# A change to a kernel

A Trainium2 kernel in raw Bass. Each change is traced through the code before it is run; then its result is given, and at the end why.

## The inputs

From the reference program:

~~~python
kernel_name = 'mk_adaln_d1_jaxref_r8_9aa6c8'
~~~

The reference program's inputs, by name, type and shape:

~~~text
L0_attn_u: float32 [4, 512, 256]
L0_attn_W_in: float32 [4640, 256]
L0_attn_conv_w: float32 [4352, 1, 4]
L0_attn_conv_b: float32 [4352]
L0_attn_z_bias: float32 [256]
L0_attn_D: float32 [32]
L0_attn_W_out: float32 [256, 256]
L0_ffn_W1: float32 [1024, 256]
L0_ffn_W2: float32 [256, 1024]
L0_ffn_W3: float32 [1024, 256]
L0_c: float32 [4, 256]
L0_wmod: float32 [256, 1536]
~~~

## The kernel

This version passes the check below. Parts that the changes do not touch are left out, as marked.

~~~python
from contextlib import ExitStack
import concourse.bass as bass
from concourse import mybir
F32 = mybir.dt.float32
F32R = mybir.dt.float32r
BF16 = mybir.dt.bfloat16
ALU = mybir.AluOpType
ACT = mybir.ActivationFunctionType
P = 128
B, L, D = 4, 512, 256
NH, HD, NS = 32, 8, 64
HID = 1024
TAPS = 4
KT = D // P
CH = L // P
TT = B * CH
JH = 4
NG = NH // JH
GT = 4
GC = JH * HD
NM = HID // P
BANK = 512
EPS = 1e-5
SLOTS = 2
PROJ_BANK = [0, 1, 4, 5]
V0 = [0, 3, 5]
NV = 6
def adaln_ssm_ffn_kernel(nc, u, w_bc, w_x, w_a, w_z, conv, d_rows, z_bias, w_out, w13, w2, c_t, wmod,
                         consts, out, sums_d):
    with ExitStack() as ctx:
        def sb(name, shape, dt, where=ctx):
            return where.enter_context(nc.sbuf_tensor(name, shape, dt))
        def sem(name):
            return ctx.enter_context(nc.semaphore(name))
        ps = ctx.enter_context(nc.psum_tensor("ps", [P, 8, BANK], F32))
        ht_hi = sb("ht_hi", [P, KT, B * L], F32R)
        ht_lo = sb("ht_lo", [P, KT, B * L], F32R)
# ... lines 38 to 45 left out
        gates = sb("gates", [P, B, 2, D], F32)
        shift = sb("shift", [P, 2, KT, B], F32)
        scale1 = sb("scale1", [P, 2, KT, B], F32)
        stats = sb("stats", [P, CH, 6], F32)
        meanvar = sb("meanvar", [P, CH, 2], F32)
        vareps = sb("vareps", [P, CH], F32)
        rstd = sb("rstd", [P, CH], F32)
        minus_half = sb("minus_half", [P, CH], F32)
        stage = sb("stage", [P, 2 * NM * D], F32)
        reg_a = ExitStack()
        wmod_sb = sb("wmod_sb", [P, KT, 6 * D], F32, reg_a)
        u_sb = sb("u_sb", [P, TT, D], F32, reg_a)
        xn = sb("xn", [P, 2, CH, D], F32, reg_a)
        wx_raw = sb("wx_raw", [P, 2, KT, P], F32, reg_a)
        wx_hi = sb("wx_hi", [P, 2, KT, P], F32R, reg_a)
        wx_lo = sb("wx_lo", [P, 2, KT, P], F32R, reg_a)
        h32 = sb("h32", [P, KT, L], F32, reg_a)
        reg_a.close()
        w13_hi = sb("w13_hi", [P, NM, 2, KT, P], F32R)
        w13_lo = sb("w13_lo", [P, NM, 2, KT, P], F32R)
        w2_hi = sb("w2_hi", [P, NM, D], F32R)
        w2_lo = sb("w2_lo", [P, NM, D], F32R)
        reg_b = ExitStack()
        c_sb = sb("c_sb", [P, KT, B], F32, reg_b)
        c_exp = sb("c_exp", [P, KT, B], F32, reg_b)
        c_silu = sb("c_silu", [P, KT, B], F32, reg_b)
        p_tok = sb("p_tok", [P, TT, NH], F32, reg_b)
        e_tok = sb("e_tok", [P, TT, NH], F32, reg_b)
        dec = sb("dec", [P, NV, B, NH], F32, reg_b)
        sums = sb("sums", [P, JH, L], F32, reg_b)
        conv_sb = sb("conv_sb", [P, NG * GT + 2, TAPS + 1], F32, reg_b)
        d_sb = sb("d_sb", [P, NH], F32, reg_b)
        wg_raw = sb("wg_raw", [P, GT, KT, P], F32, reg_b)
        wg_hi = sb("wg_hi", [P, GT, KT, P], F32R, reg_b)
        wg_lo = sb("wg_lo", [P, GT, KT, P], F32R, reg_b)
        cw_act = sb("cw_act", [P, GT, 2], F32, reg_b)
        cw_dve = sb("cw_dve", [P, GT, 3], F32, reg_b)
        p_slot = sb("p_slot", [P, TT, JH], F32, reg_b)
        acc = sb("acc", [P, 2, GT, L], F32, reg_b)
        decay = sb("decay", [P, JH, L], F32, reg_b)
        reg_c = ExitStack()
        c_rows = sb("c_rows", [P, KT, B, P], F32, reg_c)
        a_abs = sb("a_abs", [P, TT * NH], F32, reg_c)
        a_exp = sb("a_exp", [P, TT * NH], F32, reg_c)
        sums_t = sb("sums_t", [P, L], F32, reg_c)
        wa_raw = sb("wa_raw", [P, KT, NH], F32, reg_c)
        wa_hi = sb("wa_hi", [P, KT, NH], F32R, reg_c)
        wa_lo = sb("wa_lo", [P, KT, NH], F32R, reg_c)
        sp_a = sb("sp_a", [P, B, CH, NH], F32, reg_c)
        reg_c.close()
        mix = sb("mix", [P, JH, L], F32, reg_b)
        b_tok = sb("b_tok", [P, 2, 3 * P], F32, reg_b)
        yt_sb = sb("yt_sb", [2 * GC, L], F32, reg_b)
        xds = sb("xds", [P, 2, NV, GC], F32, reg_b)
        st_sb = sb("st_sb", [P, 2, 3, GC], F32, reg_b)
        xs = sb("xs", [P, 2, JH * (P + HD)], F32, reg_b)
        y_off = sb("y_off", [P, 3, GC], F32, reg_b)
        reg_b.close()
        hid_hi = sb("hid_hi", [P, NM, L], F32R)
        yv = sb("yv", [P, CH, D], F32)
        u2 = sb("u2", [P, CH, D], F32)
        sz = sb("sz", [P, KT, L], F32)
        gy = sb("gy", [P, KT, L], F32)
        hid_lo = sb("hid_lo", [P, NM, L], F32R)
        hid = sb("hid", [P, 2, L], F32)
        silu_sb = sb("silu_sb", [P, 2, L], F32)
        xn2 = sb("xn2", [P, CH, D], F32)
        h32b = sb("h32b", [P, KT, L], F32)
        h2_hi = sb("h2_hi", [P, KT, L], F32R)
        h2_lo = sb("h2_lo", [P, KT, L], F32R)
        ga_out = stage[:, 0:4 * D].rearrange("p (n c d) -> p n c d", n=2, c=2)
        gb_out = stage[:, 4 * D:6 * D].rearrange("p (n c d) -> p n c d", n=2, c=1)
        names = """
        ld_c ld_wmod ld_wmod2 ld_u0 ld_u1 ld_u2 ld_u3 ld_cst ld_wx ld_wa ld_conv ld_sum0 ld_sum1 ld_sum2 ld_sum3 st_sums ld_d ld_wg ld_wz ld_zb ld_wo
        ld_w13 ld_w2 ld_res st_out
        c_exp_done c_one c_rec c_silu_done c_rows_done mod_mm mod_ev gate_mm gate_abs gate_sign gate_ev
        bnst bnag eps1 rs half_set xn_done lnT_mm h32_done hhi_done hlo_done wx_split wa_split wz_split
        xp_mm xtap xtaps xT_mm xtok_ev a_mm abs_done aexp_done aln_done sp_done ptok_mm dk_mm
        e_done dec_done p_copy sumsT_mm sumsT_ev st_zero
        wraw_free w_split cwa cwd p_sl pool_waits dve_waits pe_waits proj tap0 taps bt bt_ev diff_done exp_done score mixed state st_copy masked
        xds_done xs_done xd_done inter intra yt_ev y_tok xs_zero yoff_done y_mid y_done
        w13_hi_done w13_split bfly w2_mm w2_hi_done w2_split
        yv_done z_mm yT_mm silu_z gated oproj res_mul x1_done bn2 ag2 eps2 rs2 xn2_done lnT2 h32b_done h2hi_done h2lo_done
        up_mm silu_done hid_done hhi2 hlo2 down_mm out_mul x2_done
        """.split()
        s = {n: sem(n) for n in names}
        block = ctx.enter_context(nc.Block())
        @block.sync
        def _(sp):
            def load(dst, src, name):
                sp.dma_start(dst, src).then_inc(s[name], 16)
            u_b = u.rearrange("(b c p) d -> b p c d", b=B, p=P)
            out_b = out.rearrange("(b c p) d -> b p c d", b=B, p=P)
            load(c_sb[:], c_t, "ld_c")
            load(u_sb[:, 0:CH, :], u_b[0], "ld_u0")
            load(cst[:], consts, "ld_cst")
            load(wmod_sb[:, :, 0:2 * D], wmod[:, :, 0:2 * D], "ld_wmod")
            load(wx_raw[:], w_x, "ld_wx")
            load(u_sb[:, CH:2 * CH, :], u_b[1], "ld_u1")
            load(wa_raw[:], w_a, "ld_wa")
            load(u_sb[:, 2 * CH:3 * CH, :], u_b[2], "ld_u2")
            load(conv_sb[:], conv, "ld_conv")
            load(u_sb[:, 3 * CH:, :], u_b[3], "ld_u3")
            load(wg_raw[:], w_bc[0], "ld_wg")
            load(wmod_sb[:, :, 2 * D:], wmod[:, :, 2 * D:], "ld_wmod2")
            load(d_sb[:], d_rows, "ld_d")
            load(wz_raw[:], w_z, "ld_wz")
            load(zb_sb[:], z_bias, "ld_zb")
            load(wo_sb[:], w_out, "ld_wo")
            load(stage[:], w13, "ld_w13")
            sp.wait_ge(s["sumsT_ev"], 1)
            for c in range(CH):
                sp.dma_start(sums_d.rearrange("(b h) (c l) -> c h b l", b=B, c=CH)[c],
                             sums_t[c * NH:(c + 1) * NH, :].rearrange("h (b l) -> h b l", b=B)).then_inc(s["st_sums"], 16)
            sp.wait_ge(s["st_sums"], 16 * CH)
            def load_sums(g, b, first=False):
                q = g * B + b
                for j in range(JH):
                    if not first:
                        sp.wait_ge(s["diff_done"], 4 * q + j - 3)
                    row = sums_d[bass.ds(b * NH + g * JH + j, 1), :]
                    sp.dma_start(sums[:, j, :], row.to_broadcast([P, L])).then_inc(s[f"ld_sum{j}"], 16)
            def load_group(g):
                sp.wait_ge(s["w_split"], g * (2 * GT))
                sp.dma_start(wg_raw[:], w_bc[bass.ds(g, 1)].rearrange("a p t k m -> p (a t) k m")).then_inc(s["ld_wg"], 16)
# ... lines 171 to 199 left out
        def _(pe):
            mm = nc.tensor.matmul
            def split_mm(o, w_hi, w_lo, x_hi, x_lo, first, last):
                mm(o, w_hi, x_hi, start=first, stop=False)
                mm(o, w_hi, x_lo, start=False, stop=False)
                return mm(o, w_lo, x_hi, start=False, stop=last)
            def modulation(kinds, bank):
                pe.wait_ge(s["c_silu_done"], 1)
                for k, kind in enumerate(kinds):
                    for m in range(KT):
                        o = ps[:, bank, (2 * k + m) * B:(2 * k + m + 1) * B]
                        for kt in range(KT):
                            i = mm(o, wmod_sb[:, kt, kind * D + m * P:kind * D + (m + 1) * P], c_silu[:, kt, :],
                                   start=(kt == 0), stop=(kt == KT - 1))
                i.then_inc(s["mod_mm"], 1)
            def norm_transposes(b):
                pe.wait_ge(s["xn_done"], CH * (b + 1))
                if b:
                    pe.wait_ge(s["h32_done"], KT * b)
                for c in range(CH):
                    for kt in range(KT):
                        i = nc.tensor.transpose(ps[:, 2 + kt, c * P:(c + 1) * P],
                                                xn[:, b % 2, c, kt * P:(kt + 1) * P], ident)
                i.then_inc(s["lnT_mm"], 1)
            def gate_rows(b):
                if b < 2:
                    pe.wait_ge(s["h32_done"], KT * B)
                else:
                    pe.wait_ge(s["gate_ev"], b - 1)
                for k, kind in enumerate((2, 5)):
                    for kt in range(KT):
                        i = mm(ps[:, 2 + b % 2, k * D:(k + 1) * D], c_rows[:, kt, b, :],
                               wmod_sb[:, kt, kind * D:(kind + 1) * D], start=(kt == 0), stop=(kt == KT - 1))
                i.then_inc(s["gate_mm"], 1)
            def x_project(b):
                pe.wait_ge(s["hlo_done"], KT * (b + 1))
                for xt in range(2):
                    n = 2 * b + xt
                    if n >= 2:
                        pe.wait_ge(s["xtaps"], 3 * (n - 1))
                    for kt in range(KT):
                        i = split_mm(ps[:, xt, :], wx_hi[:, xt, kt, :], wx_lo[:, xt, kt, :],
                                     ht_hi[:, kt, b * L:(b + 1) * L], ht_lo[:, kt, b * L:(b + 1) * L],
                                     kt == 0, kt == KT - 1)
                    i.then_inc(s["xp_mm"], 1)
            def a_project(b):
                for c in range(CH):
                    t = b * CH + c
                    for kt in range(KT):
                        i = split_mm(ps[:, 6, t * NH:(t + 1) * NH],
                                     ht_hi[:, kt, t * P:(t + 1) * P], ht_lo[:, kt, t * P:(t + 1) * P],
                                     wa_hi[:, kt, :], wa_lo[:, kt, :], kt == 0, kt == KT - 1)
                if b == B - 1:
                    i.then_inc(s["a_mm"], 1)
            def x_transposes(b):
                for xt in range(2):
                    n = 2 * b + xt
                    pe.wait_ge(s["xtaps"], 3 * (n + 1))
                    if n >= 2:
                        pe.wait_ge(s["xtok_ev"], n - 1)
                    for c in range(CH):
                        i = nc.tensor.transpose(ps[:, 4 + xt, c * P:(c + 1) * P],
                                                acc[:, n // GT, n % GT, c * P:(c + 1) * P], ident)
                    i.then_inc(s["xT_mm"], 1)
            def proj(g, b, t):
                n = (g * B + b) * GT + t
                if not (isinstance(g, int) and g == 0 and b == 0):
                    pe.wait_ge(s["taps"], (n - GT + 1) * 3)
                if b == 0:
                    pe.wait_ge(s["w_split"], (g * GT + t) * 2 + 2)
                for kt in range(KT):
                    i = split_mm(ps[:, PROJ_BANK[t], :], wg_hi[:, t, kt, :], wg_lo[:, t, kt, :],
                                 ht_hi[:, kt, b * L:(b + 1) * L], ht_lo[:, kt, b * L:(b + 1) * L],
                                 kt == 0, kt == KT - 1)
                i.then_inc(s["proj"], 1)
            pe.wait_ge(s["ld_cst"], 16)
            norm_transposes(0)
            pe.wait_ge(s["ld_wmod"], 16)
            modulation((0, 1), 0)
            pe.wait_ge(s["mod_ev"], 2)
            pe.wait_ge(s["wx_split"], 2)
            pe.wait_ge(s["wa_split"], 2)
            for b in range(B):
                if b + 1 < B:
                    norm_transposes(b + 1)
                x_project(b)
                a_project(b)
                if b:
                    x_transposes(b - 1)
            x_transposes(B - 1)
            pe.wait_ge(s["xtaps"], 3 * 2 * B)
            proj(0, 0, 0)
            pe.wait_ge(s["ld_wmod2"], 16)
            modulation((3, 4), 7)
            pe.wait_ge(s["sp_done"], 1)
            pe.wait_ge(s["mod_ev"], 4)
            mm(ps[:, 7, :], triu, sp_a[:].rearrange("p b c h -> p (b c h)"), start=True,
               stop=True).then_inc(s["ptok_mm"], 1)
            pe.wait_ge(s["xtok_ev"], 2 * B)
            for c in range(CH - 1):
                for t in range(CH - 1 - c):
                    v = V0[c] + t
# ... lines 302 to 306 left out
            def b_transposes(q, b, p, first):
                pe.wait_ge(s["taps"], 12 * q + 3 * (p + 1))
                if not first or p:
                    pe.wait_ge(s["bt_ev"], 2 * q + p)
                for c in range(CH - 1):
                    i = nc.tensor.transpose(ps[:, 6, c * P:(c + 1) * P],
                                            acc[:, b % 2, p, c * P:(c + 1) * P], ident)
                i.then_inc(s["bt"], 1)
# ... lines 315 to 328 left out
            def states(q, b):
                pe.wait_ge(s["bt_ev"], 2 * q + 2)
                pe.wait_ge(s["xds_done"], 3 * q + 3)
                for p in range(2):
                    for c in range(CH - 1):
                        n = CH - 1 - c
                        o = ps[:, 6, 3 * P + p * 48 + c * 16:3 * P + (p + 1) * 48]
                        i = mm(o, b_tok[:, p, c * P:(c + 1) * P],
                               xds[:, b % 2, V0[c]:V0[c] + n, 16 * p:16 * (p + 1)],
                               start=(c == 0), stop=(c == CH - 2))
                i.then_inc(s["state"], 1)
            def inter(q, b, first):
                pe.wait_ge(s["st_copy"], 2 * q + 2)
                if not first:
                    pe.wait_ge(s["yoff_done"], q)
                    pe.wait_ge(s["y_mid"], q)
                for c in range(1, CH):
                    for p in range(2):
                        i = mm(ps[GC:2 * GC, 7, c * P:(c + 1) * P], st_sb[:, p, c - 1, :],
                               acc[:, b % 2, 2 + p, c * P:(c + 1) * P], start=(p == 0), stop=(p == 1))
                i.then_inc(s["inter"], 1)
            def intra(q, b):
                pe.wait_ge(s["xs_done"], q + 1)
                pe.wait_ge(s["mixed"], 4 * q + 4)
                for c in range(CH):
                    for j in range(JH):
                        k = j * P + c * GC
                        i = mm(ps[0:GC, 7, c * P:(c + 1) * P], xs[:, b % 2, k:k + GC],
                               mix[:, j, c * P:(c + 1) * P], start=(j == 0), stop=(j == JH - 1))
                i.then_inc(s["intra"], 1)
            def y_transposes(q):
                pe.wait_ge(s["yt_ev"], 2 * q + 2)
                pe.sem_inc(s["pe_waits"], 1)
                for c in range(CH):
                    rows = 2 * GC if c else GC
                    i = nc.tensor.transpose(ps[:, 7, c * 2 * GC:c * 2 * GC + rows],
                                            yt_sb[0:rows, c * P:(c + 1) * P], cst[0:rows, 0, 0:rows])
                i.then_inc(s["y_tok"], 1)
            def w2_transform(n):
                if n < 2:
                    pe.wait_ge(s["taps"], 3 * (NG * B * GT - GT + n + 1))
                else:
                    pe.wait_ge(s["mixed"], NG * B * JH)
                mm(ps[:, n, :], hadamard, stage[:, NM * D + n * BANK:NM * D + (n + 1) * BANK], start=True,
                   stop=True).then_inc(s["w2_mm"], 1)
            def z_project(b, zt):
                if not isinstance(b, int):
                    pe.wait_ge(s["hid_done"], NM * (b - 1))
                elif b == 0:
                    pe.wait_ge(s["w2_split"], zt + 1)
                else:
                    pe.wait_ge(s["silu_z"], zt + 1)
                for kt in range(KT):
                    x0 = ht_hi[:, kt, bass.ds(b * L, L)]
                    x1 = ht_lo[:, kt, bass.ds(b * L, L)]
                    i = split_mm(ps[:, zt, :], wz_hi[:, zt, kt, :], wz_lo[:, zt, kt, :], x0, x1, kt == 0, kt == KT - 1)
                i.then_inc(s["z_mm"], 1)
            def step(g, b, gq=None, gr=None):
# ... lines 387 to 391 left out
                if not project:
                    pe.wait_ge(s["bfly"], 6)
                    pe.wait_ge(s["wz_split"], 2)
                if q is not None:
                    b_transposes(q, bq, 0, first)
# ... lines 397 to 452 left out
            def yT_transposes(b, bank):
                if isinstance(b, int):
                    src = x_tok[:, b * CH:(b + 1) * CH, :]
                    pe.wait_ge(s["y_done"], (NG - 1) * B + b + 1)
                else:
                    src = yv
                    pe.wait_ge(s["yv_done"], b - 1)
                    pe.wait_ge(s["x1_done"], 2 * b)
                for kt in range(KT):
                    for c in range(CH):
                        i = nc.tensor.transpose(ps[:, bank + kt, c * P:(c + 1) * P], src[:, c, kt * P:(kt + 1) * P], ident)
                    i.then_inc(s["yT_mm"], 1)
            def out_project(b, bank):
                pe.wait_ge(s["gated"], KT * (b + 1))
                for c in range(CH):
                    for kt in range(KT):
                        i = mm(ps[:, bank + c // 2, (c % 2) * D:(c % 2 + 1) * D], gy[:, kt, c * P:(c + 1) * P],
                               wo_sb[:, kt, :], start=(kt == 0), stop=(kt == KT - 1))
                    if c % 2:
                        i.then_inc(s["oproj"], 1)
            def norm2_transposes(b):
                pe.wait_ge(s["xn2_done"], CH * (b + 1))
                for kt in range(KT):
                    for c in range(CH):
                        i = nc.tensor.transpose(ps[:, 6 + kt, c * P:(c + 1) * P], xn2[:, c, kt * P:(kt + 1) * P], ident)
                    i.then_inc(s["lnT2"], 1)
# ... lines 479 to 491 left out
            def down(b, c):
                pe.wait_ge(s["out_mul"], b * CH + c + 1)
                for m in range(NM):
                    if c == 0:
                        pe.wait_ge(s["hlo2"], SLOTS + NM * b + m + 1)
                    i = split_mm(ps[:, 4 + c % 2, 0:D], hid_hi[:, m, c * P:(c + 1) * P], hid_lo[:, m, c * P:(c + 1) * P],
                                 w2_hi[:, m, :], w2_lo[:, m, :], m == 0, m == NM - 1)
                i.then_inc(s["down_mm"], 1)
# ... lines 500 to 526 left out
            norm2_transposes(0)
            out_project(1, 2)
            with pe.Fori(0, B - 2) as b:
                ffn_step(b, True, True)
            ffn_step(B - 2, True, False)
            ffn_step(B - 1, False, False)
        @block.scalar
        def _(act):
            af = nc.scalar.activation
            act.wait_ge(s["ld_c"], 16)
            af(c_exp[:], c_sb[:], ACT.Exp, scale=-1.0).then_inc(s["c_exp_done"], 1)
            def h_parts(b):
                act.wait_ge(s["lnT_mm"], b + 1)
                for kt in range(KT):
                    n = KT * b + kt
                    if b:
                        act.wait_ge(s["hlo_done"], n - 1)
                    af(h32[:, kt, :], ps[:, 2 + kt, :], ACT.Identity, bias=shift[:, 0, kt, b:b + 1],
                       scale=scale1[:, 0, kt, b:b + 1]).then_inc(s["h32_done"], 1)
                for kt in range(KT):
                    act.wait_ge(s["h32_done"], KT * b + kt + 1)
                    nc.scalar.copy(ht_hi[:, kt, b * L:(b + 1) * L], h32[:, kt, :]).then_inc(s["hhi_done"], 1)
            def x_tap(b):
                for xt in range(2):
                    n = 2 * b + xt
                    act.wait_ge(s["xp_mm"], n + 1)
                    w = conv_sb[:, NG * GT + xt, :]
                    af(acc[:, n // GT, n % GT, :], ps[:, xt, :], ACT.Identity, bias=w[:, TAPS:TAPS + 1],
                       scale=w[:, TAPS - 1:TAPS]).then_inc(s["xtap"], 1)
            def x_evacuate(b):
                for xt in range(2):
                    n = 2 * b + xt
                    act.wait_ge(s["xT_mm"], n + 1)
                    nc.scalar.copy(x_tok[:, b * CH:(b + 1) * CH, xt * P:(xt + 1) * P],
                                   ps[:, 4 + xt, :].rearrange("p (c m) -> p c m", c=CH)).then_inc(s["xtok_ev"], 1)
            act.wait_ge(s["mod_ev"], 2)
            act.wait_ge(s["ld_conv"], 16)
            h_parts(0)
            for b in range(B):
                if b + 1 < B:
                    h_parts(b + 1)
                x_tap(b)
                if b:
                    x_evacuate(b - 1)
            def gate_size(b):
                act.wait_ge(s["gate_mm"], b + 1)
                af(gates[:, b].rearrange("p k d -> p (k d)"), ps[:, 2 + b % 2, :], ACT.Abs).then_inc(s["gate_abs"], 1)
            act.wait_ge(s["a_mm"], 1)
            af(a_abs[:], ps[:, 6, :], ACT.Abs).then_inc(s["abs_done"], 1)
            act.wait_ge(s["abs_done"], 1)
            af(a_exp[:], a_abs[:], ACT.Exp, scale=-1.0).then_inc(s["aexp_done"], 1)
            act.wait_ge(s["aexp_done"], 1)
            af(a_exp[:], a_exp[:], ACT.Ln, bias=1.0).then_inc(s["aln_done"], 1)
            x_evacuate(B - 1)
            def last_tap(g, b, t):
                n = (g * B + b) * GT + t
                act.wait_ge(s["proj"], n + 1)
                af(acc[:, b % 2, t, :], ps[:, PROJ_BANK[t], :], ACT.Identity, bias=cw_act[:, t, 1:2],
                   scale=cw_act[:, t, 0:1]).then_inc(s["tap0"], 1)
            nc.scalar.copy(cw_act[:], conv_sb[:, 0:GT, TAPS - 1:TAPS + 1]).then_inc(s["cwa"], 1)
            act.wait_ge(s["xT_mm"], 2 * B)
            act.wait_ge(s["cwa"], 1)
            last_tap(0, 0, 0)
            act.wait_ge(s["p_copy"], 1)
            af(e_tok[:].rearrange("p t h -> p (t h)"), ps[:, 7, :], ACT.Exp, scale=-1.0).then_inc(s["e_done"], 1)
            act.wait_ge(s["dk_mm"], 1)
            for k in range(2):
# ... lines 594 to 596 left out
            act.wait_ge(s["sumsT_mm"], 1)
            nc.scalar.copy(sums_t[:], ps[:, 6, :]).then_inc(s["sumsT_ev"], 1)
            def b_evacuate(q, p):
                act.wait_ge(s["bt"], 2 * q + p + 1)
                nc.scalar.copy(b_tok[:, p, :], ps[:, 6, 0:3 * P]).then_inc(s["bt_ev"], 1)
            def decays(q, b, j, first):
                act.wait_ge(s[f"ld_sum{j}"], 16 * (q + 1))
                if not first:
                    act.wait_ge(s["mixed"], 4 * q + j - 3)
                for c in range(CH):
                    i = af(decay[:, j, c * P:(c + 1) * P], sums[:, j, c * P:(c + 1) * P], ACT.Relu,
                           bias=p_slot[:, b * CH + c, j:j + 1])
                i.then_inc(s["diff_done"], 1)
                act.wait_ge(s["diff_done"], 4 * q + j + 1)
                af(decay[:, j, :], decay[:, j, :], ACT.Exp, scale=-1.0).then_inc(s["exp_done"], 1)
            def inter_evacuate(r, start):
                act.wait_ge(s["inter"], r + 1)
                if not start:
                    act.wait_ge(s["y_tok"], r)
                nc.scalar.copy(yt_sb[GC:2 * GC, P:], ps[GC:2 * GC, 7, P:]).then_inc(s["yt_ev"], 1)
            def intra_evacuate(r):
                act.wait_ge(s["intra"], r + 1)
                nc.scalar.copy(yt_sb[0:GC, :], ps[0:GC, 7, :]).then_inc(s["yt_ev"], 1)
            def w2_upper(n):
                act.wait_ge(s["w2_mm"], n + 1)
                nc.scalar.copy(w2_hi[:, 2 * n:2 * n + 2, :].rearrange("p m d -> p (m d)"),
                               ps[:, n, :]).then_inc(s["w2_hi_done"], 1)
            def step(g, b, attend=True, project=True, gq=None, gr=None, first=False):
# ... lines 625 to 627 left out
                if project and b == 0:
                    if attend:
                        act.wait_ge(s["tap0"], g * (GT * B))
                    nc.scalar.copy(cw_act[:], conv_sb[:, bass.ds(g * GT, GT), TAPS - 1:TAPS + 1]).then_inc(s["cwa"], 1)
                if project and b == 1:
                    act.wait_ge(s["exp_done"], g * 4 * B) if not (isinstance(g, int) and g == 0) else None
                    nc.scalar.mul(p_slot[:], p_tok[:, :, bass.ds(g * JH, JH)], -1.0).then_inc(s["p_sl"], 1)
                    act.wait_ge(s["p_sl"], g + 1)
                if attend:
# ... lines 637 to 676 left out
            def silu_gate(b):
                for zt in range(2):
                    act.wait_ge(s["z_mm"], 2 * b + zt + 1)
                    if not (isinstance(b, int) and b == 0):
                        act.wait_ge(s["gated"], KT * (b - 1) + zt + 1)
                    af(sz[:, zt, :], ps[:, zt, :], ACT.Silu, bias=zb_sb[:, zt:zt + 1]).then_inc(s["silu_z"], 1)
            def h2_parts(b):
                for kt in range(KT):
                    act.wait_ge(s["lnT2"], KT * b + kt + 1)
                    af(h32b[:, kt, :], ps[:, 6 + kt, :], ACT.Identity, bias=shift[:, 1, kt, bass.ds(b, 1)],
                       scale=scale1[:, 1, kt, bass.ds(b, 1)]).then_inc(s["h32b_done"], 1)
                for kt in range(KT):
                    act.wait_ge(s["h32b_done"], KT * b + kt + 1)
                    nc.scalar.copy(h2_hi[:, kt, :], h32b[:, kt, :]).then_inc(s["h2hi_done"], 1)
            def hidden(b):
                for m in range(NM):
                    n = b * NM + m
                    act.wait_ge(s["up_mm"], n + 1)
                    af(silu_sb[:, m % 2, :], ps[:, m % 2, :], ACT.Silu).then_inc(s["silu_done"], 1)
                    act.wait_ge(s["hid_done"], n + 1)
                    nc.scalar.copy(hid_hi[:, m, :], hid[:, m % 2, :]).then_inc(s["hhi2"], 1)
            act.wait_ge(s["ld_zb"], 16)
            inter_evacuate(NG * B - 1, False)
# ... lines 700 to 713 left out
        def _(dve):
# ... lines 715 to 719 left out
            dve.wait_ge(s["c_one"], 1)
            nc.vector.reciprocal(c_exp[:], c_exp[:]).then_inc(s["c_rec"], 1)
            dve.wait_ge(s["c_rec"], 1)
            tt(c_silu[:], c_sb[:], c_exp[:], ALU.mult).then_inc(s["c_silu_done"], 1)
            dve.wait_ge(s["c_silu_done"], 1)
            def statistics(src, n, names):
                st, ag, ep, rs, done = names
                for c in range(CH):
                    nc.vector.bn_stats(stats[:, c, :], src[:, c, :]).then_inc(s[st], 1)
                for c in range(CH):
                    dve.wait_ge(s[st], n * CH + c + 1)
                    dve.sem_inc(s["dve_waits"], 1)
                    nc.vector.bn_aggr(meanvar[:, c, :], stats[:, c, :]).then_inc(s[ag], 1)
                dve.wait_ge(s[ag], n * CH + CH)
                ts(vareps[:], meanvar[:, :, 1], EPS, None, ALU.add).then_inc(s[ep], 1)
            def normalise(src, dst, n, names):
                st, ag, ep, rs, done = names
                dve.wait_ge(s[rs], n + 1)
                for c in range(CH):
                    ts(dst[:, c, :], src[:, c, :], meanvar[:, c, 0:1], rstd[:, c:c + 1], ALU.subtract,
                       ALU.mult).then_inc(s[done], 1)
            norm1_names = ("bnst", "bnag", "eps1", "rs", "xn_done")
            norm2_names = ("bn2", "ag2", "eps2", "rs2", "xn2_done")
            def statistics1(b):
                dve.wait_ge(s[f"ld_u{b}"], 16)
                statistics(u_sb[:, b * CH:(b + 1) * CH, :], b, norm1_names)
            def normalise1(b):
                if b >= 2:
                    dve.wait_ge(s["lnT_mm"], b - 1)
                normalise(u_sb[:, b * CH:(b + 1) * CH, :], xn[:, b % 2], b, norm1_names)
            def taps(a, bank, w, name, n, between=()):
                for k in range(TAPS - 1):
                    d = k + 1
                    if k:
                        dve.wait_ge(s[name], n + k)
                    stt(a[:, d:], ps[:, bank, 0:L - d], w[:, TAPS - 1 - d:TAPS - d], a[:, d:], ALU.mult,
                        ALU.add).then_inc(s[name], 1)
                    if k < len(between):
                        between[k]()
            def x_taps(b):
                for xt in range(2):
                    n = 2 * b + xt
                    dve.wait_ge(s["xtap"], n + 1)
                    taps(acc[:, n // GT, n % GT, :], xt, conv_sb[:, NG * GT + xt, :], "xtaps", 3 * n)
            def modulation(n):
                dve.wait_ge(s["mod_mm"], n + 1)
                mod = ps[:, 7 * n, 0:2 * KT * B].rearrange("p (k m b) -> p k m b", k=2, m=KT)
                nc.vector.tensor_copy(shift[:, n], mod[:, 0]).then_inc(s["mod_ev"], 1)
                ts(scale1[:, n], mod[:, 1], 1.0, None, ALU.add).then_inc(s["mod_ev"], 1)
            def gate_rows(b):
# ... lines 770 to 773 left out
                if b < 2:
                    dve.wait_ge(s["lnT_mm"], B)
                else:
                    dve.wait_ge(s["gate_ev"], b - 1)
                ts(sign, gp, 0.0, 2.0, ALU.is_ge, ALU.mult).then_inc(s["gate_sign"], 1)
                ts(gt, gt, 0.25, None, ALU.max).then_inc(s["gate_sign"], 1)
                dve.wait_ge(s["gate_sign"], 2 * b + 2)
                stt(gt, sign, -1.0, gt, ALU.add, ALU.mult).then_inc(s["gate_ev"], 1)
            statistics1(0)
            normalise1(0)
            dve.wait_ge(s["ld_wx"], 16)
            nc.vector.tensor_copy(wx_hi[:], wx_raw[:]).then_inc(s["wx_split"], 1)
            dve.wait_ge(s["wx_split"], 1)
            tt(wx_lo[:], wx_raw[:], wx_hi[:].bitcast(F32), ALU.subtract).then_inc(s["wx_split"], 1)
            statistics1(1)
            modulation(0)
            normalise1(1)
            dve.wait_ge(s["ld_wa"], 16)
            nc.vector.tensor_copy(wa_hi[:], wa_raw[:]).then_inc(s["wa_split"], 1)
            dve.wait_ge(s["wa_split"], 1)
            tt(wa_lo[:], wa_raw[:], wa_hi[:].bitcast(F32), ALU.subtract).then_inc(s["wa_split"], 1)
            statistics1(2)
            normalise1(2)
            statistics1(3)
            dve.wait_ge(s["ld_conv"], 16)
            x_taps(0)
            normalise1(3)
            for b in range(1, B):
                x_taps(b)
            dve.wait_ge(s["aln_done"], 1)
            stt(sp_a[:].rearrange("p b c h -> p (b c h)"), ps[:, 6, :], 0.0, a_exp[:], ALU.max,
                ALU.add).then_inc(s["sp_done"], 1)
            modulation(1)
            nc.vector.tensor_copy(cw_dve[:], conv_sb[:, 0:GT, 0:3]).then_inc(s["cwd"], 1)
            dve.wait_ge(s["ptok_mm"], 1)
            nc.vector.tensor_copy(p_tok[:].rearrange("p t h -> p (t h)"), ps[:, 7, :]).then_inc(s["p_copy"], 1)
            def mix_head(q, j, first):
                dve.wait_ge(s["score"], 4 * q + j + 1)
                dve.wait_ge(s["masked"], 4 * q + j + 1)
                if not first:
                    dve.wait_ge(s["intra"], q)
                tt(mix[:, j, :], ps[:, 2 + j % 2, :], decay[:, j, :], ALU.mult).then_inc(s["mixed"], 1)
            def conv_tile(g, b, t, between=()):
                n = (g * B + b) * GT + t
                dve.wait_ge(s["tap0"], n + 1)
                taps(acc[:, b % 2, t, :], PROJ_BANK[t], cw_dve[:, t, :], "taps", 3 * n, between)
            def copy_states(q, first):
                dve.wait_ge(s["state"], q + 1)
                for a in range(2):
                    src = ps[NS * a:NS * (a + 1), 6, 3 * P:3 * P + 96].rearrange("n (p t w) -> n p t w", p=2, t=3)
                    for p in range(2):
                        k = 2 * HD * p + HD * a
                        i = nc.vector.tensor_copy(st_sb[NS * a:NS * (a + 1), p, :, k:k + HD],
                                                  src[:, p, :, HD * a:HD * (a + 1)])
                    i.then_inc(s["st_copy"], 1)
            def y_combine(gq, q, b):
# ... lines 830 to 832 left out
                def from_earlier():
                    dve.wait_ge(s["y_tok"], q + 1)
                    e = e_tok[:, b * CH + 1:(b + 1) * CH, bass.ds(gq * JH, JH)]
                    tt(y_off[:].rearrange("p c (j e) -> p c j e", j=JH),
                       y[:, 1:, 1].rearrange("p c (j e) -> p c j e", j=JH),
                       e.unsqueeze(3).to_broadcast([P, 3, JH, HD]), ALU.mult).then_inc(s["yoff_done"], 1)
                def inside():
                    dve.wait_ge(s["xd_done"], q + 1)
                    tt(x, y[:, :, 0], x, ALU.add).then_inc(s["y_mid"], 1)
                def total():
                    dve.wait_ge(s["yoff_done"], q + 1)
                    dve.wait_ge(s["y_mid"], q + 1)
                    tt(x_later, x_later, y_off[:], ALU.add).then_inc(s["y_done"], 1)
                return from_earlier, inside, total
            def w2_lower(n):
                dve.wait_ge(s["w2_hi_done"], n + 1)
                w = w2_lo[:, 2 * n:2 * n + 2, :].rearrange("p m d -> p (m d)")
                h = w2_hi[:, 2 * n:2 * n + 2, :].rearrange("p m d -> p (m d)")
                tt(w, ps[:, n, :], h.bitcast(F32), ALU.subtract).then_inc(s["w2_split"], 1)
            def step(g, b, attend=True, project=True, gq=None, gr=None, first=False):
                bq = (b - 1) % B
                q = gq * B + bq if attend else None
                if project and b == 0:
                    if attend:
                        dve.wait_ge(s["taps"], g * (3 * GT * B))
                    nc.vector.tensor_copy(cw_dve[:], conv_sb[:, bass.ds(g * GT, GT), 0:3]).then_inc(s["cwd"], 1)
                if project:
                    if b == 0:
# ... lines 861 to 895 left out
            def gate(b):
                for kt in range(KT):
                    dve.wait_ge(s["yT_mm"], KT * b + kt + 1)
                    dve.wait_ge(s["silu_z"], KT * b + kt + 1)
                    if not (isinstance(b, int) and b == 0):
                        dve.wait_ge(s["oproj"], 2 * b)
                    bank = 4 if isinstance(b, int) and b == 0 else 2
                    tt(gy[:, kt, :], ps[:, bank + kt, :], sz[:, kt, :], ALU.mult).then_inc(s["gated"], 1)
            def residual1(b):
                dve.wait_ge(s["ld_res"], (b + 1) * 16)
                ga = gates[:, bass.ds(b, 1), 0, :].to_broadcast([P, 2, D])
                bank = 4 if isinstance(b, int) and b == 0 else 2
                for h in range(2):
# ... lines 909 to 911 left out
                    if not (isinstance(b, int) and b == 0):
                        dve.wait_ge(s["x1_done"], n - 1)
                    tt(ga_out[:, h], o, ga, ALU.mult).then_inc(s["res_mul"], 1)
                for h in range(2):
                    n = 2 * b + h
# ... lines 917 to 919 left out
            def norm2(b):
                dve.wait_ge(s["ld_c"], 16)
                if not (isinstance(b, int) and b == 0):
                    dve.wait_ge(s["lnT2"], KT * b)
                dve.wait_ge(s["x1_done"], 2 * b + 2)
                statistics(x_tok[:, bass.ds(b * CH, CH), :], b, norm2_names)
                normalise(x_tok[:, bass.ds(b * CH, CH), :], xn2[:], b, norm2_names)
            def h2_low(b):
                for kt in range(KT):
                    dve.wait_ge(s["h2hi_done"], KT * b + kt + 1)
                    tt(h2_lo[:, kt, :], h32b[:, kt, :], h2_hi[:, kt, :].bitcast(F32),
                       ALU.subtract).then_inc(s["h2lo_done"], 1)
            def hidden(b):
                for m in range(NM):
                    n = b * NM + m
                    dve.wait_ge(s["silu_done"], n + 1)
                    dve.wait_ge(s["hlo2"], n + 1)
                    tt(hid[:, m % 2, :], ps[:, 2 + m % 2, :], silu_sb[:, m % 2, :], ALU.mult).then_inc(s["hid_done"], 1)
                    if m:
                        hidden_low(n - 1, m - 1)
                hidden_low(b * NM + NM - 1, NM - 1)
            def hidden_low(n, m):
                dve.wait_ge(s["hhi2"], n + 1)
                tt(hid_lo[:, m, :], hid[:, m % 2, :], hid_hi[:, m, :].bitcast(F32), ALU.subtract).then_inc(s["hlo2"], 1)
            def residual2(b, c):
                n = b * CH + c
                dve.wait_ge(s["down_mm"], n + 1)
                x = x_tok[:, bass.ds(n, 1), :]
                t = gb_out[:, c % 2]
                dve.wait_ge(s["x2_done"], n + 1)
                tt(t, ps[:, 4 + c % 2, 0:D].unsqueeze(1), gates[:, bass.ds(b, 1), 1, :], ALU.mult).then_inc(s["out_mul"], 1)
                dve.wait_ge(s["out_mul"], SLOTS + n + 1)
                tt(x, x, t, ALU.add).then_inc(s["x2_done"], 1)
            def ffn_step(b, normed, ahead):
                hidden(b)
# ... lines 955 to 983 left out
        def _(pool):
            gp = nc.gpsimd
            def await_unit(name, value):
                pool.wait_ge(s[name], value)
                pool.sem_inc(s["pool_waits"], 1)
            gp.memset(minus_half[:], -0.5).then_inc(s["half_set"], 1)
            gp.memset(rstd[:], 1.0).then_inc(s["half_set"], 1)
            pool.wait_ge(s["half_set"], 2)
            gp.tensor_tensor(rstd[:], rstd[:], minus_half[:], ALU.pow).then_inc(s["half_set"], 1)
            gp.memset(st_sb[:], 0.0).then_inc(s["st_zero"], 1)
            gp.memset(xs[:], 0.0).then_inc(s["xs_zero"], 1)
            pool.wait_ge(s["half_set"], 3)
            pool.wait_ge(s["c_silu_done"], 1)
            def split_tile(g, t):
                n = (g * GT + t) * 2
                gp.tensor_copy(wg_hi[:, t], wg_raw[:, t]).then_inc(s["w_split"], 1)
                await_unit("w_split", n + 1)
                gp.tensor_tensor(wg_lo[:, t], wg_raw[:, t], wg_hi[:, t].bitcast(F32), ALU.subtract).then_inc(s["w_split"], 1)
            def inverse_root(n, eps_name, name):
                await_unit(eps_name, n + 1)
                gp.tensor_tensor(rstd[:], vareps[:], minus_half[:], ALU.pow).then_inc(s[name], 1)
            def h_low(b):
                for kt in range(KT):
                    pool.wait_ge(s["hhi_done"], KT * b + kt + 1)
                    gp.tensor_tensor(ht_lo[:, kt, b * L:(b + 1) * L], h32[:, kt, :],
                                     ht_hi[:, kt, b * L:(b + 1) * L].bitcast(F32), ALU.subtract).then_inc(s["hlo_done"], 1)
            inverse_root(0, "eps1", "rs")
            for kt in range(KT):
                for b in range(B):
                    gp.tensor_copy(c_rows[:, kt, b, :],
                                   c_silu[:, kt, b:b + 1].to_broadcast([P, P])).then_inc(s["c_rows_done"], 1)
            for b in range(B):
                if b + 1 < B:
                    inverse_root(b + 1, "eps1", "rs")
                h_low(b)
            pool.wait_ge(s["ld_wg"], 16)
            for t in range(GT):
                split_tile(0, t)
            pool.wait_ge(s["ld_wz"], 16)
            gp.tensor_copy(wz_hi[:], wz_raw[:]).then_inc(s["wz_split"], 1)
            pool.wait_ge(s["wz_split"], 1)
            gp.tensor_tensor(wz_lo[:], wz_raw[:], wz_hi[:].bitcast(F32), ALU.subtract).then_inc(s["wz_split"], 1)
            pool.wait_ge(s["ld_d"], 16)
            def scale_x(gq, q, b, first, second):
                if not first:
                    await_unit("state", q)
                for c in range(CH - 1):
# ... lines 1031 to 1034 left out
                    o4 = xds[:, b % 2, V0[c]:V0[c] + n, :].rearrange("p t (j e) -> p t j e", j=JH)
                    gp.tensor_tensor(o4, x4, d4, ALU.mult).then_inc(s["xds_done"], 1)
                if not (first or second):
                    await_unit("intra", q - 1)
                x = x_tok[:, b * CH:(b + 1) * CH, bass.ds(gq * GC, GC)]
                own = xs[:, b % 2].rearrange("p (j n) -> p j n", j=JH)[:, :, 0:P]
                own = own.rearrange("p j (c w) -> p c j w", c=CH)[:, :, :, 0:HD]
                gp.tensor_copy(own, x.rearrange("p c (j e) -> p c j e", j=JH)).then_inc(s["xs_done"], 1)
                await_unit("xs_done", q + 1)
                await_unit("xds_done", 3 * q + 3)
                x4 = x.rearrange("p c (j e) -> p c j e", j=JH)
                d4 = d_sb[:, bass.ds(gq * JH, JH)].unsqueeze(1).unsqueeze(3).to_broadcast([P, CH, JH, HD])
                gp.tensor_tensor(x4, x4, d4, ALU.mult).then_inc(s["xd_done"], 1)
            def mask(q, j):
                await_unit("exp_done", 4 * q + j + 1)
                v = decay[:, j, :].rearrange("p (c l) -> p c l", c=CH)
                gp.affine_select(out=v, in_=v, compare_op=ALU.is_ge, fill=0.0, base=0, pattern=[[0, CH], [1, P]],
                                 channel_multiplier=-1).then_inc(s["masked"], 1)
            def step(g, b, gq, first=False, split=False, ffn_tile=None):
# ... lines 1054 to 1056 left out
                for j in range(JH):
# ... lines 1058 to 1060 left out
                    if split and j % 2:
                        if j == 1:
                            await_unit("ld_wg", (g + 2) * 16)
                        for t in range(j - 1, j + 1):
                            await_unit("proj", (g * B + B - 1) * GT + t + 1)
                            split_tile(g + 1, t)
            pool.wait_ge(s["dec_done"], 1)
            pool.wait_ge(s["xs_zero"], 1)
            pool.wait_ge(s["xtok_ev"], 2 * B)
            w13r = stage[:].rearrange("p (m h k n) -> p m h k n", m=NM, h=2, k=KT)
            def split_ffn(m):
                if isinstance(m, int):
                    pool.wait_ge(s["ld_w13"], 16)
                    pool.wait_ge(s["xp_mm"], 2 * B)
                    pool.wait_ge(s["hlo_done"], KT * B)
                    pool.wait_ge(s["gate_ev"], B)
                hi, lo, raw = (w[:, bass.ds(m, 1)] for w in (w13_hi, w13_lo, w13r))
                gp.tensor_copy(hi, raw).then_inc(s["w13_hi_done"], 1)
                await_unit("w13_hi_done", m + 1)
                gp.tensor_tensor(lo, raw, hi.bitcast(F32), ALU.subtract).then_inc(s["w13_split"], 1)
            for b in range(1, B):
                step(0, b, 0, first=(b == 1), split=(b == B - 1), ffn_tile=(b - 2 if b > 1 else None))
            with pool.Fori(1, NG - 1) as g:
                for b in range(B):
                    step(g, b, (g - 1 if b == 0 else g), split=(b == B - 1), ffn_tile=(g + 1 if b == 1 else None))
            half = [stage[:, 0:NM * D], stage[:, NM * D:]]
            def butterfly(k):
                w = 1 << k
                src = half[k % 2].rearrange("p (n e w d) -> p n e (w d)", e=2, w=w, d=D)
                dst = half[1 - k % 2].rearrange("p (n e w d) -> p n e (w d)", e=2, w=w, d=D)
                if k:
                    pool.wait_ge(s["bfly"], 2 * k)
                gp.tensor_tensor(dst[:, :, 0], src[:, :, 0], src[:, :, 1], ALU.add).then_inc(s["bfly"], 1)
                gp.tensor_tensor(dst[:, :, 1], src[:, :, 0], src[:, :, 1], ALU.subtract).then_inc(s["bfly"], 1)
            for b in range(B):
                step(NG - 1, b, NG - 2 if b == 0 else NG - 1)
                if b == 0:
                    pool.wait_ge(s["ld_w2"], 16)
                if b < 3:
                    butterfly(b)
            step(None, 0, NG - 1)
            def y_values(b):
                gp.tensor_copy(yv[:], x_tok[:, bass.ds(b * CH, CH), :]).then_inc(s["yv_done"], 1)
            inverse_root(0, "eps2", "rs2")
            inverse_root(1, "eps2", "rs2")
# ... lines 1106 to 1116 left out
    def tiles(w):
        return k_major(w).reshape(P, KT, -1, P).transpose(0, 2, 1, 3)
# ... lines 1119 to 1148 left out
def kernel(**inputs):
# ... lines 1150 to 1155 left out
    for name, a in _layout(inputs).items():
        a = _np.ascontiguousarray(a)
        arrays[f"in_{name}"] = a
        args.append(nc.dram_tensor(f"in_{name}", a.shape, _mybir.dt.from_np(a.dtype), kind="ExternalInput").ap())
    args.append(nc.dram_tensor("out_0", (B * L, D), _mybir.dt.float32, kind="ExternalOutput").ap())
    args.append(nc.dram_tensor("running_sums", (B * NH, L), _mybir.dt.float32).ap())
# ... lines 1162 to 1165 left out
~~~

## The check

Each version is built for the chip and then run in the instruction-level simulator with its race detector on. The run must end, and the outputs must be finite and agree with the reference within bounds. A version can fail by a data race, a semaphore race, a deadlock, NaN or inf, wrong values, a read of memory that it has not written, or a refusal by the build. The simulator fills memory that was never written with NaN and refuses most reads of bytes that still belong to an earlier tile. The race detector takes semaphore waits and drains, with what follows from them, as order. Queue order serves between TensorE's matmuls and transposes, except in the row-tile case below; on another engine it does not order a compute instruction's write after an earlier compute instruction's read, whatever the distance. It also counts as data races, when nothing orders them, two engines on one PSUM bank and 32-partition quadrant, reads included; two matmuls from different row tiles of one tiling mode into one bank and quadrant; and two Pool instructions in which different Q7 cores both read or both write the same 16 partitions, the cores being counted from each operand's start partition. A wait on an engine's compute instruction covers its earlier compute instructions. Most reads of SBUF or PSUM bytes last written under another tensor's name are refused, padding included.

## Change 1, to the kernel above

~~~diff
--- before.py
+++ after.py
@@ -59,20 +59,20 @@
         wx_raw = sb("wx_raw", [P, 2, KT, P], F32, reg_a)
         wx_hi = sb("wx_hi", [P, 2, KT, P], F32R, reg_a)
         wx_lo = sb("wx_lo", [P, 2, KT, P], F32R, reg_a)
-        h32 = sb("h32", [P, KT, L], F32, reg_a)
+        h32 = sb("h32", [P, 2, KT, L], F32, reg_a)
         reg_a.close()
         w13_hi = sb("w13_hi", [P, NM, 2, KT, P], F32R)
         w13_lo = sb("w13_lo", [P, NM, 2, KT, P], F32R)
         w2_hi = sb("w2_hi", [P, NM, D], F32R)
         w2_lo = sb("w2_lo", [P, NM, D], F32R)
         reg_b = ExitStack()
+        sums = sb("sums", [P, JH, L], F32, reg_b)
         c_sb = sb("c_sb", [P, KT, B], F32, reg_b)
         c_exp = sb("c_exp", [P, KT, B], F32, reg_b)
         c_silu = sb("c_silu", [P, KT, B], F32, reg_b)
         p_tok = sb("p_tok", [P, TT, NH], F32, reg_b)
         e_tok = sb("e_tok", [P, TT, NH], F32, reg_b)
         dec = sb("dec", [P, NV, B, NH], F32, reg_b)
-        sums = sb("sums", [P, JH, L], F32, reg_b)
         conv_sb = sb("conv_sb", [P, NG * GT + 2, TAPS + 1], F32, reg_b)
         d_sb = sb("d_sb", [P, NH], F32, reg_b)
         wg_raw = sb("wg_raw", [P, GT, KT, P], F32, reg_b)
@@ -88,9 +88,7 @@
         a_abs = sb("a_abs", [P, TT * NH], F32, reg_c)
         a_exp = sb("a_exp", [P, TT * NH], F32, reg_c)
         sums_t = sb("sums_t", [P, L], F32, reg_c)
-        wa_raw = sb("wa_raw", [P, KT, NH], F32, reg_c)
-        wa_hi = sb("wa_hi", [P, KT, NH], F32R, reg_c)
-        wa_lo = sb("wa_lo", [P, KT, NH], F32R, reg_c)
+        wa_sb = sb("wa_sb", [P, KT, NH], F32, reg_c)
         sp_a = sb("sp_a", [P, B, CH, NH], F32, reg_c)
         reg_c.close()
         mix = sb("mix", [P, JH, L], F32, reg_b)
@@ -119,7 +117,7 @@
         ld_c ld_wmod ld_wmod2 ld_u0 ld_u1 ld_u2 ld_u3 ld_cst ld_wx ld_wa ld_conv ld_sum0 ld_sum1 ld_sum2 ld_sum3 st_sums ld_d ld_wg ld_wz ld_zb ld_wo
         ld_w13 ld_w2 ld_res st_out
         c_exp_done c_one c_rec c_silu_done c_rows_done mod_mm mod_ev gate_mm gate_abs gate_sign gate_ev
-        bnst bnag eps1 rs half_set xn_done lnT_mm h32_done hhi_done hlo_done wx_split wa_split wz_split
+        bnst bnag eps1 rs half_set xn_done lnT_mm h32_done hhi_done hlo_done wx_split wz_split
         xp_mm xtap xtaps xT_mm xtok_ev a_mm abs_done aexp_done aln_done sp_done ptok_mm dk_mm
         e_done dec_done p_copy sumsT_mm sumsT_ev st_zero
         wraw_free w_split cwa cwd p_sl pool_waits dve_waits pe_waits proj tap0 taps bt bt_ev diff_done exp_done score mixed state st_copy masked
@@ -142,7 +140,7 @@
             load(wmod_sb[:, :, 0:2 * D], wmod[:, :, 0:2 * D], "ld_wmod")
             load(wx_raw[:], w_x, "ld_wx")
             load(u_sb[:, CH:2 * CH, :], u_b[1], "ld_u1")
-            load(wa_raw[:], w_a, "ld_wa")
+            load(wa_sb[:], w_a, "ld_wa")
             load(u_sb[:, 2 * CH:3 * CH, :], u_b[2], "ld_u2")
             load(conv_sb[:], conv, "ld_conv")
             load(u_sb[:, 3 * CH:, :], u_b[3], "ld_u3")
@@ -243,14 +241,13 @@
                                      kt == 0, kt == KT - 1)
                     i.then_inc(s["xp_mm"], 1)
             def a_project(b):
+                pe.wait_ge(s["h32_done"], KT * (b + 1))
                 for c in range(CH):
                     t = b * CH + c
                     for kt in range(KT):
-                        i = split_mm(ps[:, 6, t * NH:(t + 1) * NH],
-                                     ht_hi[:, kt, t * P:(t + 1) * P], ht_lo[:, kt, t * P:(t + 1) * P],
-                                     wa_hi[:, kt, :], wa_lo[:, kt, :], kt == 0, kt == KT - 1)
-                if b == B - 1:
-                    i.then_inc(s["a_mm"], 1)
+                        i = mm(ps[:, 6, t * NH:(t + 1) * NH], h32[:, b % 2, kt, c * P:(c + 1) * P], wa_sb[:, kt, :],
+                               start=(kt == 0), stop=(kt == KT - 1))
+                i.then_inc(s["a_mm"], 1)
             def x_transposes(b):
                 for xt in range(2):
                     n = 2 * b + xt
@@ -278,12 +275,12 @@
             modulation((0, 1), 0)
             pe.wait_ge(s["mod_ev"], 2)
             pe.wait_ge(s["wx_split"], 2)
-            pe.wait_ge(s["wa_split"], 2)
+            pe.wait_ge(s["ld_wa"], 16)
             for b in range(B):
                 if b + 1 < B:
                     norm_transposes(b + 1)
+                a_project(b)
                 x_project(b)
-                a_project(b)
                 if b:
                     x_transposes(b - 1)
             x_transposes(B - 1)
@@ -539,13 +536,14 @@
                 act.wait_ge(s["lnT_mm"], b + 1)
                 for kt in range(KT):
                     n = KT * b + kt
-                    if b:
-                        act.wait_ge(s["hlo_done"], n - 1)
-                    af(h32[:, kt, :], ps[:, 2 + kt, :], ACT.Identity, bias=shift[:, 0, kt, b:b + 1],
+                    if b >= 2:
+                        act.wait_ge(s["hlo_done"], n - 3)
+                        act.wait_ge(s["a_mm"], b - 1)
+                    af(h32[:, b % 2, kt, :], ps[:, 2 + kt, :], ACT.Identity, bias=shift[:, 0, kt, b:b + 1],
                        scale=scale1[:, 0, kt, b:b + 1]).then_inc(s["h32_done"], 1)
                 for kt in range(KT):
                     act.wait_ge(s["h32_done"], KT * b + kt + 1)
-                    nc.scalar.copy(ht_hi[:, kt, b * L:(b + 1) * L], h32[:, kt, :]).then_inc(s["hhi_done"], 1)
+                    nc.scalar.copy(ht_hi[:, kt, b * L:(b + 1) * L], h32[:, b % 2, kt, :]).then_inc(s["hhi_done"], 1)
             def x_tap(b):
                 for xt in range(2):
                     n = 2 * b + xt
@@ -571,7 +569,7 @@
             def gate_size(b):
                 act.wait_ge(s["gate_mm"], b + 1)
                 af(gates[:, b].rearrange("p k d -> p (k d)"), ps[:, 2 + b % 2, :], ACT.Abs).then_inc(s["gate_abs"], 1)
-            act.wait_ge(s["a_mm"], 1)
+            act.wait_ge(s["a_mm"], B)
             af(a_abs[:], ps[:, 6, :], ACT.Abs).then_inc(s["abs_done"], 1)
             act.wait_ge(s["abs_done"], 1)
             af(a_exp[:], a_abs[:], ACT.Exp, scale=-1.0).then_inc(s["aexp_done"], 1)
@@ -788,10 +786,6 @@
             statistics1(1)
             modulation(0)
             normalise1(1)
-            dve.wait_ge(s["ld_wa"], 16)
-            nc.vector.tensor_copy(wa_hi[:], wa_raw[:]).then_inc(s["wa_split"], 1)
-            dve.wait_ge(s["wa_split"], 1)
-            tt(wa_lo[:], wa_raw[:], wa_hi[:].bitcast(F32), ALU.subtract).then_inc(s["wa_split"], 1)
             statistics1(2)
             normalise1(2)
             statistics1(3)
@@ -1005,7 +999,7 @@
             def h_low(b):
                 for kt in range(KT):
                     pool.wait_ge(s["hhi_done"], KT * b + kt + 1)
-                    gp.tensor_tensor(ht_lo[:, kt, b * L:(b + 1) * L], h32[:, kt, :],
+                    gp.tensor_tensor(ht_lo[:, kt, b * L:(b + 1) * L], h32[:, b % 2, kt, :],
                                      ht_hi[:, kt, b * L:(b + 1) * L].bitcast(F32), ALU.subtract).then_inc(s["hlo_done"], 1)
             inverse_root(0, "eps1", "rs")
             for kt in range(KT):
@@ -1073,6 +1067,7 @@
                     pool.wait_ge(s["ld_w13"], 16)
                     pool.wait_ge(s["xp_mm"], 2 * B)
                     pool.wait_ge(s["hlo_done"], KT * B)
+                    pool.wait_ge(s["a_mm"], B)
                     pool.wait_ge(s["gate_ev"], B)
                 hi, lo, raw = (w[:, bass.ds(m, 1)] for w in (w13_hi, w13_lo, w13r))
                 gp.tensor_copy(hi, raw).then_inc(s["w13_hi_done"], 1)
~~~

### Trace

1. The hunks, in order.
- `h32` becomes `[P, 2, KT, L]` in `reg_a`.
- `sums` moves to the head of `reg_b`.
- `wa_raw/wa_hi/wa_lo` become one F32 `wa_sb` in `reg_c`; `sp_a` moves down.
- Semaphore `wa_split` goes; the load goes to `wa_sb`.
- `a_project` waits on `h32_done`, runs plain fp32 matmuls into bank 6, and increments `a_mm` for each b.
- PE waits on `ld_wa`; `a_project` now precedes `x_project`.
- ACT `h_parts` uses slot `b % 2`, waiting `hlo_done >= n - 3` and `a_mm >= b - 1` for b >= 2.
- ACT waits `a_mm >= B`; DVE loses the wa split and its waits.
- Pool `h_low` reads the slot; `split_ffn` waits on `a_mm`.

2. `reg_a` in bytes per partition: `wmod_sb` 12288, `u_sb` 16384, `xn` 8192, the three wx tensors 6144, so `h32` starts at 43008. It ended at 47104 and now ends at 51200. The overlay is `w13_hi` 16384, `w13_lo` 16384, `w2_hi` 8192, `w2_lo` 8192, so `reg_b` starts at 49152. Slot 1, kt 1 of `h32` occupies 49152 to 51200, exactly the bytes of `sums[:, 0, :]` in the new order. `c_sb` moves to 57344 and is clear of `h32`, so its early load and reads are untouched.

3. Can a DMA into `sums[:, 0]` meet a live `h32[:, 1, 1]`? The last users are at b=3: the ACT write and copy, the Pool subtraction and the PE `a_project(3)`. Every `load_sums` stands behind `sp.wait_ge(s["sumsT_ev"], 1)`. That increment is on an ACT copy behind `sumsT_mm`, which PE issues after `a_project(3)` and `x_project(3)`; the latter waited for `hlo_done >= 8`. All three engines are covered. Each `load_sums` fills a complete row on all partitions before `ld_sum{j}` lets ACT read it, so no byte is read under the old name.

4. Tensors following in `reg_b`: `sums` 8192, three small tensors of 32 each, `p_tok` 2048, `e_tok` 2048, `dec` 3072. The total is 15456 in both orders, so `conv_sb` and everything after keep their places. `hid_hi` covers the first 16384 bytes in both cases. Its first write follows `up_mm` in the FFN, behind `y_done`, `xd_done` and the second norm, by which time `sums`, `p_tok`, `e_tok` and `dec` have had their last readers. The set of overlapped tensors is the same; only the rows of `hid_hi` differ.

5. `reg_c`: `c_rows` 4096, `a_abs` 2048, `a_exp` 2048, `sums_t` 2048, so `wa_sb` is at 10240 to 10496 and `sp_a` at 10496 to 12544. The overlay is `mix` 0 to 8192, `b_tok` to 11264, `yt_sb` to 13312, `xds` to 14848, then `st_sb` and `xs`. The early Pool memsets of `st_sb` and `xs` lie above 12544. `sp_a` now shares 768 bytes with `b_tok` rather than 256. Its readers are PE matmuls up to `dk_mm`, and `b_tok` is written by ACT after `bt`, a later PE increment. `yt_sb` comes later still, after `inter` or `intra`. No conflict.

6. Slot reuse by hand. b=0 and b=1 write fresh slots. b=2, kt=0: n=4, so `hlo_done >= 1`, the Pool read of (0,0); kt=1: n=5, so `hlo_done >= 2`, the read of (0,1). `a_mm >= 1` is `a_project(0)`. b=3, kt=1: n=7, `hlo_done >= 4` is (1,1), and `a_mm >= 2` is `a_project(1)`. Does ACT's own copy of the old slot still need order against the new write? Pool's subtraction waited for `hhi_done` of that copy, so the same `hlo_done` carries it.

7. New PE reads. `a_project(b)` waits `h32_done >= 2(b+1)`: 2, 4, 6, 8, exactly the two kt writes of that batch. `wa_sb` is written only by the DMA of `ld_wa`, and PE waits for 16. The column index `c * P` within slot b corresponds to the old `t * P` in `ht_hi`. Operands are F32 in SBUF, `[128,128]` stationary and `[128,32]` moving, output fp32 in bank 6. Each 32-column group finishes before the next starts; the Trainium skill's PSUM page says the first matmul's flag clears bits over the bank, not data, so finished columns stay. The product is at least as exact as the split form.

8. Deadlock? PE at b=0: `norm_transposes(1)`, `a_project(0)`, `x_project(0)`. ACT does `h_parts(0)`, `h_parts(1)`, `x_tap(0)`, then `h_parts(2)` wanting `lnT_mm >= 3` and `a_mm >= 1`. `a_project(0)` is issued before `norm_transposes(2)`, so the new wait never asks for more PE progress than `lnT_mm` does. For b=3, `a_project(1)` precedes `norm_transposes(3)` likewise. `norm_transposes(3)` needs `normalise1(3)`, after `x_taps(0)`, which needs `xp_mm` 2; those come from PE at b=0. No cycle.

9. `a_mm` has one incrementing engine and reaches 4. ACT's `a_mm >= B` guards the whole of bank 6 before `a_abs`. In `split_ffn` the added wait follows `xp_mm >= 8`, by which PE has finished all `a_project` calls, so it costs nothing.

10. What did the removed DVE waits cover? Next comes `statistics1(2)`: `stats` was last read by `bn_aggr`, already awaited by `bnag`. `meanvar`, read by `normalise1(1)`, is overwritten only after a wait on the new `bnst` count, which covers earlier DVE instructions. `vareps` was last read by Pool before `rs`, which `normalise1(1)` awaited. On PE, `wa_split` also covered `modulation(0)` reading bank 0, but `mod_ev >= 2` remains.

11. Late writes over the rest of `h32`: `w2_lo` reaches 49152 and `w2_hi` stops at 40960, below it. `w2_lo` is written by DVE after `w2_hi_done`, behind `w2_mm`, a PE increment long after `a_project(3)` and the `hlo_done` wait. `w13_lo` ends at 32768. Peak space is unchanged because `reg_b` keeps its total and the later layout dominates `reg_a` and `reg_c`. `step` and `gate_rows` are partly left out, but nothing printed there names `h32` or `wa_*`.

12. The riskiest access is the DMA into `sums[:, 0]` over `h32` slot 1, kt 1. It is closed by `sp.wait_ge(s["sumsT_ev"], 1)` with PE's `hlo_done` wait behind it. The slot reuse in `h_parts` is closed by `n - 3` and `b - 1`. No fault was found, so the forecast is a pass.

Verdict before the run: it passes the check (chance of passing: 93 in 100).

### Result

The version passed the check.

## Why change 1 passed

A near version read memory that it had not written, or went out of bounds:

~~~text
RuntimeError: Attempt to read data for sbuf tensor c_silu (id: 37) accessed memory that's potentially conflicting with
  - h32 (line 32, 
~~~

From that version to this one:

~~~diff
--- before.py
+++ after.py
@@ -67,4 +67,5 @@
         w2_lo = sb("w2_lo", [P, NM, D], F32R)
         reg_b = ExitStack()
+        sums = sb("sums", [P, JH, L], F32, reg_b)
         c_sb = sb("c_sb", [P, KT, B], F32, reg_b)
         c_exp = sb("c_exp", [P, KT, B], F32, reg_b)
@@ -73,5 +74,4 @@
         e_tok = sb("e_tok", [P, TT, NH], F32, reg_b)
         dec = sb("dec", [P, NV, B, NH], F32, reg_b)
-        sums = sb("sums", [P, JH, L], F32, reg_b)
         conv_sb = sb("conv_sb", [P, NG * GT + 2, TAPS + 1], F32, reg_b)
         d_sb = sb("d_sb", [P, NH], F32, reg_b)
~~~

The growth of `h32` was the likeliest break. Counted from the start of `reg_a`, its slot 1, kt 1 spans bytes 49152 to 51200, past the 49152 where `reg_b` begins. The line that keeps it right is `sums = sb("sums", [P, JH, L], F32, reg_b)`, placed before `c_sb`. The overlapped 2048 bytes are then `sums[:, 0, :]`, not loaded until `sp.wait_ge(s["sumsT_ev"], 1)`, by which time PE has passed `a_project(3)` and the wait for `hlo_done` 8.

The near version kept `sums` after `dec`, so `c_sb`, `c_exp` and `c_silu` began at 49152, and `c_silu` held 49216 to 49248. `h_parts(1)` writes `h32[:, 1, 1]` over it. The message names a read of `c_silu` conflicting with `h32`. It does not name the reader; likely it is PE's `modulation((3, 4), 7)`, which can still read `c_silu` after that write. With `sums` first, `c_silu` is at 57408, clear of `h32`.

The deciding rule is the check's refusal of bytes last written under another tensor's name, seen in the message. Slot reuse is closed separately by `hlo_done` at `n - 3` and `a_mm` at `b - 1`.

On a chip. No chip run of this version is shown, and a pass in the simulator leaves that open.

The trace in hindsight. The forecast was right. Steps 2 and 3 decided it: they placed the overlap at 49152 to 51200, found `c_sb` moved clear, and ordered the `sums` load behind every `h32` user. Step 2 did not name `c_silu`, the tensor in the near message, but it follows `c_sb` by 64 bytes and is clear too. Recounted sizes, offsets and waits agree. The pass settles, in the simulator, the doubts on `wa_sb` in fp32, the new `a_mm` waits and the shifted `sp_a`. Step 11 touched left-out lines of `step` and `gate_rows`. Step 4's order before `hid_hi` leans partly on FFN lines that are left out.

To carry over. When a tensor in an overlaid region grows, add up byte offsets to find which tensor of the next region it now covers. Check that this tensor is first written after the last use of the grown one, and that no small long-lived tensor lies there.
